# Initial credits on the output, store and low-rank handshake semaphores, with every wait on them rebased

A Trainium2 kernel in raw Bass, reviewed for correctness before it was run.

## The reference

~~~python
import numpy as np
import jax
import jax.numpy as jnp
def _softmax(x, axis=-1):
    return jax.nn.softmax(x, axis=axis)
def _gelu(x):
    return jax.nn.gelu(x, approximate=True)
def _silu(x):
    return jax.nn.silu(x)
def _sigmoid(x):
    return jax.nn.sigmoid(x)
def _layernorm(x, axis=-1, eps=1e-05):
    m = jnp.mean(x, axis=axis, keepdims=True)
    v = jnp.var(x, axis=axis, keepdims=True)
    return (x - m) / jnp.sqrt(v + eps)
def _scatter_add(tgt, idx, src, axis=0):
    return tgt.at[idx].add(src)
def _segment_sum(src, seg, n):
    return jax.ops.segment_sum(src, seg, n)
kernel_name = 'mk_adaln_ffn_d1_seqx_r2_ff45a4'
def setup_inputs(seed: int=0):
    np.random.seed(seed)
    _w = jnp.asarray
    def _rec_inputs():
        import jax
        import jax.numpy as jnp
        _rk = jax.random.key(seed)
        x = -0.000125 + 0.9999 * jax.random.normal(jax.random.fold_in(_rk, 1), (32, 128, 2048), jnp.float32)
        _lenS = 128 - jax.random.randint(jax.random.fold_in(_rk, 7), (32,), 0, max(1, 128 // 4) + 1, jnp.int32)
        _lenS2 = 128 - jax.random.randint(jax.random.fold_in(_rk, 8), (32,), 0, max(1, 128 // 4) + 1, jnp.int32)
        cond_128 = 0.0061147 + 1.02565 * jax.random.normal(jax.random.fold_in(_rk, 11), (32, 128), jnp.float32)
        fside_S_0 = -0.022604 + 0.987366 * jax.random.normal(jax.random.fold_in(_rk, 12), (128,), jnp.float32)
        return (x, cond_128, fside_S_0)
    x, cond_128, fside_S_0 = _rec_inputs()
    def _L0_cond_setup():
        import jax, jax.numpy as jnp
        import numpy as np
        from jax import lax
        N, C_IN, L = (32, 128, 2048)
        C_OUT, K, GROUPS = (128, 9, 4)
        C_DIM, PAD, STRIDE = (128, 4, 1)
        key = jax.random.key(seed)
        k1, k2, k3, k4, k5 = jax.random.split(key, 5)
        x = jax.random.normal(k1, (N, C_IN, L), dtype=jnp.float32)
        c = jax.random.normal(k2, (N, C_DIM), dtype=jnp.float32)
        weight = jax.random.normal(k3, (C_OUT, C_IN // GROUPS, K), dtype=jnp.float32)
        c_weight = jax.random.normal(k4, (C_OUT, C_DIM), dtype=jnp.float32)
        bias = jax.random.normal(k5, (C_OUT,), dtype=jnp.float32)
        return {'x': x, 'c': c, 'weight': weight, 'c_weight': c_weight, 'bias': bias}
    _L0_cond_all = _L0_cond_setup()
    _L0_cond_in = {k: v for k, v in _L0_cond_all.items() if k in ('weight', 'c_weight')}
    del _L0_cond_all
    def _L0_ffn_setup():
        import jax, jax.numpy as jnp
        import numpy as np
        B, T, D_IN, D_OUT = (8, 1024, 2048, 2048)
        N_LORAS, RANK = (16, 32)
        SCALING = 1.0
        key = jax.random.key(seed)
        ks = jax.random.split(key, 8)
        std = 1.0 / D_IN ** 0.5
        x = jax.random.normal(ks[0], (B, T, D_IN), dtype=jnp.float32)
        idx = jax.random.randint(ks[1], (B,), 0, N_LORAS)
        gate = jax.nn.one_hot(idx, N_LORAS, dtype=jnp.float32)
        kernel = jax.random.normal(ks[2], (D_IN, D_OUT), dtype=jnp.float32) * std
        bias = jnp.zeros((D_OUT,), dtype=jnp.float32)
        lora_A = jax.random.normal(ks[3], (N_LORAS, RANK, D_IN), dtype=jnp.float32) * std
        lora_B = jax.random.normal(ks[4], (N_LORAS, D_OUT, RANK), dtype=jnp.float32) * 0.01
        lora_A_shared = jax.random.normal(ks[5], (RANK, D_IN), dtype=jnp.float32) * std
        lora_B_shared = jax.random.normal(ks[6], (D_OUT, RANK), dtype=jnp.float32) * 0.01
        return {'x': x, 'gate': gate, 'kernel': kernel, 'bias': bias, 'lora_A': lora_A, 'lora_B': lora_B, 'lora_A_shared': lora_A_shared, 'lora_B_shared': lora_B_shared}
    _L0_ffn_all = _L0_ffn_setup()
    _L0_ffn_in = {k: v for k, v in _L0_ffn_all.items() if k in ('gate', 'kernel', 'bias', 'lora_A', 'lora_B', 'lora_A_shared', 'lora_B_shared')}
    del _L0_ffn_all
    return {'x': x, 'cond_128': cond_128, 'fside_S_0': fside_S_0, 'L0_cond_weight': _L0_cond_in['weight'], 'L0_cond_c_weight': _L0_cond_in['c_weight'], 'L0_ffn_gate': _L0_ffn_in['gate'], 'L0_ffn_kernel': _L0_ffn_in['kernel'], 'L0_ffn_bias': _L0_ffn_in['bias'], 'L0_ffn_lora_A': _L0_ffn_in['lora_A'], 'L0_ffn_lora_B': _L0_ffn_in['lora_B'], 'L0_ffn_lora_A_shared': _L0_ffn_in['lora_A_shared'], 'L0_ffn_lora_B_shared': _L0_ffn_in['lora_B_shared']}
def reference(x, cond_128, fside_S_0, L0_cond_weight, L0_cond_c_weight, L0_ffn_gate, L0_ffn_kernel, L0_ffn_bias, L0_ffn_lora_A, L0_ffn_lora_B, L0_ffn_lora_A_shared, L0_ffn_lora_B_shared):
    import jax
    import jax.numpy as jnp
    def _L0_cond_ref(x, c, weight, c_weight, bias):
        import jax, jax.numpy as jnp
        import numpy as np
        from jax import lax
        N, C_IN, L = (32, 128, 2048)
        C_OUT, K, GROUPS = (128, 9, 4)
        C_DIM, PAD, STRIDE = (128, 4, 1)
        out = lax.conv_general_dilated(x, weight, window_strides=(STRIDE,), padding=[(PAD, PAD)], dimension_numbers=('NCH', 'OIH', 'NCH'), feature_group_count=GROUPS)
        ctx = jnp.einsum('nd,od->no', c, c_weight)
        out = out + ctx[:, :, None] + bias[None, :, None]
        return out
    def _L0_ffn_ref(x, gate, kernel, bias, lora_A, lora_B, lora_A_shared, lora_B_shared):
        import jax, jax.numpy as jnp
        import numpy as np
        B, T, D_IN, D_OUT = (8, 1024, 2048, 2048)
        N_LORAS, RANK = (16, 32)
        SCALING = 1.0
        base_out = jnp.matmul(x, kernel) + bias
        b = gate.shape[0]
        x_flat = x.reshape(b, -1, x.shape[-1])
        A_eff = jnp.einsum('bn,nri->bri', gate, lora_A)
        B_eff = jnp.einsum('bn,nor->bor', gate, lora_B)
        Ax = jnp.einsum('bri,bti->btr', A_eff, x_flat)
        delta_flat = jnp.einsum('bor,btr->bto', B_eff, Ax)
        Ax_s = jnp.einsum('ri,bti->btr', lora_A_shared, x_flat)
        delta_flat = delta_flat + jnp.einsum('or,btr->bto', lora_B_shared, Ax_s)
        delta = delta_flat.reshape(x.shape[:-1] + (kernel.shape[-1],))
        return base_out + (SCALING * delta).astype(base_out.dtype)
    x = x + _L0_ffn_ref(_L0_cond_ref(x, cond_128, L0_cond_weight, L0_cond_c_weight, fside_S_0), L0_ffn_gate, L0_ffn_kernel, L0_ffn_bias, L0_ffn_lora_A, L0_ffn_lora_B, L0_ffn_lora_A_shared, L0_ffn_lora_B_shared)
    return x
_drawn_inputs = setup_inputs
def setup_inputs(seed=0):
    import zlib
    import numpy as np
    out = dict(_drawn_inputs(seed))
    spreads = {'L0_ffn_bias': (0.0, 0.8)}
    factors = {}
    for name, (base, spread) in spreads.items():
        noise = np.random.default_rng([zlib.crc32(name.encode()), seed]).standard_normal(out[name].shape)
        drawn = base * np.exp(spread * noise) if base else spread * noise
        out[name] = jnp.asarray(drawn.astype(out[name].dtype))
    for name, factor in factors.items():
        out[name] = (out[name] * factor).astype(out[name].dtype)
    return out
~~~

## The kernel before

This version passed the check below.

~~~python
from contextlib import ExitStack
import concourse.bass as bass
from concourse import mybir
F32 = mybir.dt.float32
F32R = mybir.dt.float32r
ALU = mybir.AluOpType
AX_X = mybir.AxisListType.X
P = 128
NS, CH, L = 32, 128, 2048
GR, TAPS, PAD = 4, 9, 4
GC = CH // GR
S4 = 4
HALF = L // 2
NQ = HALF // S4
QC = NQ // P
NCH = HALF // P
XW = HALF + PAD
XQ = NQ + 2
MB = L // 512
NB, RANK, NL = 8, 32, 16
SPB = NS // NB
R2 = 2 * RANK
TILES = 2 * NS
def build(nc, x, cond, conv_bias, conv_w, c_weight, gate, W, ffn_bias, lora_A, lora_B, lora_As, lora_Bs, out):
    mixed_A = nc.dram_tensor("mixed_A", (2, P, NCH, NB * RANK), F32, kind="Internal").ap()
    shared_A = nc.dram_tensor("shared_A", (P, 2 * NCH, RANK), F32, kind="Internal").ap()
    mixed_B = nc.dram_tensor("mixed_B", (NB * RANK, L), F32, kind="Internal").ap()
    shared_B = nc.dram_tensor("shared_B", (RANK, L), F32, kind="Internal").ap()
    partial_ax = nc.dram_tensor("partial_ax", (NS, R2, P), F32, kind="Internal").ap()
    with ExitStack() as ctx:
        def sb(name, shape, dt=F32):
            return ctx.enter_context(nc.sbuf_tensor(name, shape, dt))
        def sem(name):
            return ctx.enter_context(nc.semaphore(name))
        w_hi = sb("w_hi", [P, NCH, L], F32R)
        w_lo = sb("w_lo", [P, NCH, L], F32R)
        y_t = sb("y_t", [P, NCH, 2, P], F32R)
        stage = sb("stage", [P, 2, L])
        x_raw = sb("x_raw", [P, 4, XW])
        cv_xq = sb("cv_xq", [P, GR * NQ + GR * XQ])
        x_hi = sb("x_hi", [P, GR, XQ], F32R)
        x_lo = sb("x_lo", [P, GR, XQ], F32R)
        cw_hi = sb("cw_hi", [P, 3, GR, P], F32R)
        cw_lo = sb("cw_lo", [P, 3, GR, P], F32R)
        b_mat = sb("b_mat", [P, L])
        w_raw = sb("w_raw", [P, L])
        a_raw = sb("a_raw", [P, NCH, R2])
        a_parts = sb("a_parts", [P, NCH, 2 * R2], F32R)
        ident = sb("ident", [P, P])
        ax_tmp = sb("ax_tmp", [R2, 2 * P])
        ax = sb("ax", [P, P])
        ax_prev = sb("ax_prev", [R2, P])
        ctx_bias = sb("ctx_bias", [P, NS, GR])
        bias_col = sb("bias_col", [P, GR])
        gate_sb = sb("gate_sb", [NB, NL])
        rep = sb("rep", [P, RANK])
        gate_col = sb("gate_col", [P, NL // 4 * NB])
        acc = ctx.enter_context(nc.psum_tensor("acc", [P, MB, 512], F32))
        cps = ctx.enter_context(nc.psum_tensor("cps", [P, 4, 512], F32))
        conv_out = cv_xq[:, 0:GR * NQ].rearrange("p (g q) -> p g q", g=GR)
        x_quads = cv_xq[:, GR * NQ:].rearrange("p (g q) -> p g q", g=GR)
        w_stage = [w_raw, b_mat]
        x_flat = x_raw[:].rearrange("p s w -> p (s w)")
        y_f32 = y_t[:].bitcast(F32)
        y_hi_out = y_t[:, :, 0, :].rearrange("p k (g o) -> p g k o", g=GR)
        y_lo_out = y_t[:, :, 1, :].rearrange("p k (g o) -> p g k o", g=GR)
        y_hi_in = y_f32[:, :, 0, :].rearrange("p k (g o) -> p g k o", g=GR)
        conv_ps = cps[:, 0:2, :].rearrange("p a (g q) -> p (a g) q", q=NQ)
        turn_ps = cps[:, 2:4, :].rearrange("p a (g k) -> p (a g) k", k=NQ)
        turned = turn_ps.rearrange("p g (k o) -> p g k o", o=GC)
        ax_ps = cps[:, 2, 0:2 * P]
        W_v = W.rearrange("(h c q s) m -> h c s q m", h=2, c=QC, s=S4)
        wpad = cv_xq[:, 0:15 * GC].rearrange("p (k i) -> p k i", i=GC)
        cwT4 = cv_xq[:, 480:992]
        condT = cv_xq[:, 992:1024]
        bt = cv_xq[:, 0:1024]
        a_stage = cv_xq[:, 0:1024]
        G = cv_xq[:, 1024:2048]
        wraw = b_mat[:, 0:GC * TAPS].rearrange("p (i k) -> p k i", k=TAPS)
        cw_raw = b_mat[:, 288:416]
        cond_raw = b_mat[0:NS, 416:544]
        gate_exp = a_raw[0:NB].rearrange("p a b -> p (a b)")
        b_stage = a_raw[:].rearrange("p a b -> p (a b)")
        loraA_buf = [stage[:, 0, :], stage[:, 1, :], x_flat[:, 0:2048], x_flat[:, 2048:4096]]
        loraB_buf = [loraA_buf[1], loraA_buf[2], loraA_buf[3], loraA_buf[0]]
        As_raw = stage[0:RANK, 0, :]
        Bs_raw = stage[:, 1, 0:512]
        Bs_out = stage[:, 1, 512:1024]
        as_stage = cv_xq[:, 0:512]
        small_in = sem("small_in")
        la_raw_in = [sem(f"la_raw_in{i}") for i in range(4)]
        lb_raw_in = [sem(f"lb_raw_in{i}") for i in range(4)]
        as_raw_in = sem("as_raw_in")
        bs_raw_in = sem("bs_raw_in")
        id_ready = sem("id_ready")
        wpad_zero = sem("wpad_zero")
        wpad_ready = sem("wpad_ready")
        gexp_ready = sem("gexp_ready")
        rep_ready = sem("rep_ready")
        cwt_done = sem("cwt_done")
        ctxt_done = sem("ctxt_done")
        ctxt_ready = sem("ctxt_ready")
        gcol_done = sem("gcol_done")
        gcol_ready = sem("gcol_ready")
        ctx_done = sem("ctx_done")
        ctx_ready = sem("ctx_ready")
        g_ready = sem("g_ready")
        cw_hi_ready = sem("cw_hi_ready")
        cw_lo_ready = sem("cw_lo_ready")
        amix_done = sem("amix_done")
        amix_copied = sem("amix_copied")
        amix_out = sem("amix_out")
        as_done = sem("as_done")
        as_copied = sem("as_copied")
        as_out = sem("as_out")
        bt_done = sem("bt_done")
        bt_ready = sem("bt_ready")
        bmix_done = sem("bmix_done")
        bmix_copied = sem("bmix_copied")
        bmix_out = sem("bmix_out")
        bs_done = sem("bs_done")
        bs_copied = sem("bs_copied")
        bs_out = sem("bs_out")
        edge_zero = sem("edge_zero")
        w_in = [sem("w_in0"), sem("w_in1")]
        w_hi_ready = sem("w_hi_ready")
        w_lo_ready = sem("w_lo_ready")
        w_chunk_used = sem("w_chunk_used")
        x_in = [sem(f"x_in{i}") for i in range(4)]
        xq_act = sem("xq_act")
        xq_dve = sem("xq_dve")
        x_hi_ready = sem("x_hi_ready")
        x_lo_ready = sem("x_lo_ready")
        conv_done = sem("conv_done")
        conv_copied = sem("conv_copied")
        turn_done = sem("turn_done")
        y_hi_ready = sem("y_hi_ready")
        y_lo_ready = sem("y_lo_ready")
        a_in = sem("a_in")
        as_in = sem("as_in")
        a_hi_ready = sem("a_hi_ready")
        a_lo_ready = sem("a_lo_ready")
        ax_done = sem("ax_done")
        ax_upper = sem("ax_upper")
        ax_sum = sem("ax_sum")
        ax_ready = sem("ax_ready")
        ax_stored = sem("ax_stored")
        axp_in = sem("axp_in")
        bs_in = sem("bs_in")
        b_in = sem("b_in")
        ffn_done = sem("ffn_done")
        out_dve = sem("out_dve")
        out_act = sem("out_act")
        stored = [sem("stored0"), sem("stored1")]
        part_in = [sem("part_in0"), sem("part_in1")]
        pre_added = sem("pre_added")
        def phases(eng, step):
            for ph in range(2):
                with eng.Fori(0, NB - 1) as i:
                    for j in range(SPB):
                        step(i, ph, j)
                for j in range(SPB):
                    step(NB - 1, ph, j)
        def load_x(eng, n, ph, slot):
            src = x[n][:, 0:XW] if ph == 0 else x[n][:, L - XW:L]
            eng.dma_start(x_raw[:, slot, :], src).then_inc(x_in[slot], 16)
        block = ctx.enter_context(nc.Block())
        @block.sync
        def _(sp):
            sp.dma_start(b_mat[:, 0:GC * TAPS], conv_w.rearrange("o i k -> o (i k)")).then_inc(small_in, 16)
            sp.dma_start(cw_raw, c_weight).then_inc(small_in, 16)
            sp.dma_start(cond_raw, cond).then_inc(small_in, 16)
            sp.dma_start(gate_sb[:], gate).then_inc(small_in, 16)
            with nc.allow_non_contiguous_dma(reason="128 bias values, one per partition"):
                for s in range(S4):
                    sp.dma_start(bias_col[s * GC:(s + 1) * GC, :],
                                 conv_bias.rearrange("(g o) -> o g", g=GR)).then_inc(small_in, 16)
            for k in range(4):
                sp.dma_start(loraA_buf[k], lora_A[4 * k:4 * k + 4].rearrange("n r l -> (n r) l")).then_inc(la_raw_in[k], 16)
            for k in range(4):
                sp.wait_ge(amix_copied, k + 1)
                sp.dma_start(mixed_A[k // 2, :, 4 * (k % 2):4 * (k % 2) + 4, :],
                             a_stage.rearrange("p (k n) -> p k n", k=4)).then_inc(amix_out, 16)
                if k == 3:
                    sp.dma_start(As_raw, lora_As).then_inc(as_raw_in, 16)
            def load_lora_B(k):
                for m in range(4):
                    sp.dma_start(loraB_buf[k][:, 512 * m:512 * m + 512].rearrange("p (n r) -> p n r", r=RANK),
                                 lora_B[:, (4 * k + m) * P:(4 * k + m + 1) * P, :].rearrange("n p r -> p n r")
                                 ).then_inc(lb_raw_in[k], 16)
            for k in range(3):
                load_lora_B(k)
            sp.wait_ge(as_done, 1)
            load_lora_B(3)
            sp.wait_ge(as_copied, 1)
            sp.dma_start(shared_A, as_stage.rearrange("p (k r) -> p k r", r=RANK)).then_inc(as_out, 16)
            for k in range(8):
                sp.wait_ge(bmix_copied, k + 1)
                sp.dma_start(mixed_B.rearrange("(t p) m -> p t m", p=P)[:, :, 256 * k:256 * k + 256],
                             b_stage.rearrange("p (t m) -> p t m", t=2)).then_inc(bmix_out, 16)
                if k == 1:
                    sp.dma_start(Bs_raw.rearrange("p (k r) -> p k r", r=RANK),
                                 lora_Bs.rearrange("(k p) r -> p k r", p=P)).then_inc(bs_raw_in, 16)
                if k == 3:
                    load_x(sp, 0, 0, 0)
                if k == 5:
                    load_x(sp, 1, 0, 1)
                    load_x(sp, 2, 0, 2)
            sp.wait_ge(bs_copied, 1)
            for k in range(4):
                sp.dma_start(shared_B.rearrange("r (j k m) -> k r j m", k=4, m=P)[k],
                             Bs_out[k * RANK:(k + 1) * RANK].rearrange("r (j m) -> r j m", m=P)).then_inc(bs_out, 16)
            sp.wait_ge(amix_out, 64)
            sp.wait_ge(as_out, 16)
            sp.wait_ge(bmix_out, 128)
            sp.dma_start(a_raw[:, :, RANK:R2], shared_A[:, 0:NCH, :]).then_inc(as_in, 16)
            sp.dma_start(a_raw[:, :, 0:RANK], mixed_A[0, :, :, 0:RANK]).then_inc(a_in, 16)
            def step(i, ph, j):
                t = 32 * ph + 4 * i + j
                n = 4 * i + j
                last = type(i) is int
                if ph == 1 and not (last and j == 3):
                    sp.wait_ge(stored[(j + 1) % 2], 16 * (16 * ph + 2 * i + (j + 1) // 2))
                sp.wait_ge(out_dve, t)
                if not (last and j >= 1):
                    load_x(sp, n + 3, ph, (j + 3) % 4)
                elif ph == 0:
                    load_x(sp, j - 1, 1, (j + 3) % 4)
                if ph == 0:
                    sp.wait_ge(ax_ready, t + 1)
                    sp.dma_start(partial_ax[n], ax[0:R2, :]).then_inc(ax_stored, 16)
                elif not (last and j == 3):
                    sp.wait_ge(ax_ready, t + 1)
                    sp.dma_start(ax_prev[:], partial_ax[n + 1]).then_inc(axp_in, 16)
                    sp.dma_start(stage[:, (j + 1) % 2, :], out[n + 1]).then_inc(part_in[(j + 1) % 2], 16)
                if ph == 1 and j == 0:
                    sp.dma_start(b_mat[0:RANK, :], mixed_B.rearrange("(b r) m -> b r m", r=RANK)[i]).then_inc(b_in, 16)
                if j == 0 and not (last and ph == 1):
                    sp.wait_ge(a_lo_ready, 8 * ph + i + 1)
                    if last:
                        sp.dma_start(a_raw[:, :, RANK:R2], shared_A[:, NCH:2 * NCH, :]).then_inc(as_in, 16)
                        sp.dma_start(a_raw[:, :, 0:RANK], mixed_A[1, :, :, 0:RANK]).then_inc(a_in, 16)
                    else:
                        sp.dma_start(a_raw[:, :, 0:RANK],
                                     mixed_A[ph].rearrange("p k (b r) -> b p k r", r=RANK)[i + 1]).then_inc(a_in, 16)
                sp.wait_ge(out_dve, t + 1)
                if ph == 0:
                    sp.wait_ge(out_act, t + 1)
                sp.dma_start(out[n], stage[:, j % 2, :]).then_inc(stored[j % 2], 16)
                if ph == 0 and last and j == 3:
                    sp.wait_ge(stored[0], 16 * 16)
                    sp.dma_start(stage[:, 0, :], out[0]).then_inc(part_in[0], 16)
                    sp.wait_ge(ax_stored, 16 * NS)
                    sp.dma_start(ax_prev[:], partial_ax[0]).then_inc(axp_in, 16)
                    sp.wait_ge(w_lo_ready, 2 * NCH)
                    sp.wait_ge(bs_out, 64)
                    sp.dma_start(b_mat[RANK:R2, :], shared_B).then_inc(bs_in, 16)
                    sp.dma_start(b_mat[R2:R2 + 1, :], ffn_bias.rearrange("(a m) -> a m", a=1)).then_inc(bs_in, 16)
            phases(sp, step)
            sp.wait_ge(stored[0], 16 * NS)
            sp.wait_ge(stored[1], 16 * NS)
        @block.gpsimd
        def _(pool):
            nc.gpsimd.memset(ident[:], 0.0).then_inc(id_ready, 1)
            pool.wait_ge(id_ready, 1)
            nc.gpsimd.affine_select(out=ident[:], in_=ident[:], compare_op=ALU.not_equal, fill=1.0, base=0,
                                    pattern=[[-1, P]], channel_multiplier=1).then_inc(id_ready, 1)
            pool.wait_ge(id_ready, 2)
            nc.gpsimd.memset(ax[R2:R2 + 1, :], 1.0).then_inc(id_ready, 1)
            pool.wait_ge(id_ready, 3)
            def step(i, ph, j):
                t = 4 * i + j
                pool.wait_ge(x_in[j], 16 * (8 + i + 1))
                pool.wait_ge(part_in[j % 2], 16 * (2 * i + j // 2 + 1))
                nc.gpsimd.tensor_tensor(stage[:, j % 2, HALF:L], stage[:, j % 2, HALF:L],
                                        x_raw[:, j, PAD:XW], ALU.add).then_inc(pre_added, 1)
            with pool.Fori(0, NB) as i:
                for j in range(SPB):
                    step(i, 1, j)
        @block.scalar
        def _(act):
            def load_w(k):
                if k >= 2:
                    act.wait_ge(w_lo_ready, k - 1)
                act.dma_start(w_stage[k % 2][:], W_v[k // NCH, k % NCH // S4, k % S4]).then_inc(w_in[k % 2], 16)
            def split_w(k):
                act.wait_ge(w_in[k % 2], 16 * (k // 2 + 1))
                if k == 2 * NCH - 1:
                    act.wait_ge(ffn_done, NS)
                elif k >= NCH:
                    act.wait_ge(w_chunk_used, k % NCH + 1)
                nc.scalar.copy(w_hi[:, k % NCH, :], w_stage[k % 2][:]).then_inc(w_hi_ready, 1)
            def x_rearrange(slot, in_value, t_plus_1, ph, first=False):
                act.wait_ge(x_in[slot], in_value)
                if not first:
                    act.wait_ge(x_lo_ready, t_plus_1 - 1)
                else:
                    act.wait_ge(edge_zero, 1)
                for g in range(2):
                    for r in range(S4):
                        ins = nc.scalar.copy(x_quads[r * GC:(r + 1) * GC, g, 1 - ph:1 - ph + NQ + 1],
                                             x_raw[g * GC:(g + 1) * GC, slot, r:XW:S4])
                ins.then_inc(xq_act, 1)
            def x_split(t_plus_1, first=False):
                act.wait_ge(xq_act, t_plus_1)
                act.wait_ge(xq_dve, t_plus_1)
                if not first:
                    act.wait_ge(conv_done, t_plus_1 - 1)
                nc.scalar.copy(x_hi[:], x_quads).then_inc(x_hi_ready, 1)
            def y_split(t_plus_1):
                act.wait_ge(turn_done, t_plus_1)
                nc.scalar.copy(y_hi_out, turned).then_inc(y_hi_ready, 1)
            def a_split(k_plus_1, as_value):
                act.wait_ge(a_in, 16 * k_plus_1)
                act.wait_ge(as_in, as_value)
                nc.scalar.copy(a_parts[:, :, 0:R2], a_raw[:]).then_inc(a_hi_ready, 1)
            load_w(0)
            act.wait_ge(cwt_done, 1)
            for d in range(3):
                ins = nc.scalar.copy(cw_hi[:, d].rearrange("p g (s o) -> p s g o", s=S4),
                                     cps[:, d, :].rearrange("p (s g o) -> p s g o", s=S4, g=GR))
            ins.then_inc(cw_hi_ready, 1)
            act.wait_ge(ctxt_done, 1)
            load_w(1)
            for k in range(NCH):
                split_w(k)
                if k + 2 < NCH:
                    load_w(k + 2)
            for k in range(8):
                act.wait_ge(bt_done, k + 1)
                if k == 0:
                    act.wait_ge(amix_out, 64)
                    act.wait_ge(as_out, 16)
                else:
                    act.wait_ge(bmix_done, k)
                nc.scalar.copy(bt, acc[:, 0:2, :].rearrange("p a n -> p (a n)")).then_inc(bt_ready, 1)
            x_rearrange(0, 16, 1, 0, first=True)
            x_split(1, first=True)
            x_rearrange(1, 16, 2, 0)
            x_split(2)
            y_split(1)
            a_split(1, 16)
            def step(i, ph, j):
                t = 32 * ph + 4 * i + j
                last = type(i) is int
                act.wait_ge(ax_done, t + 1)
                act.wait_ge(ax_ready, t)
                nc.scalar.copy(ax_tmp[:], ax_ps[R2:P, :]).then_inc(ax_upper, 1)
                if ph == 0 and last and j == 2:
                    load_w(NCH)
                    load_w(NCH + 1)
                more = not (ph == 1 and last)
                if more or j < 2:
                    nph = 1 if last and j >= 2 else ph
                    x_rearrange((j + 2) % 4, 16 * (8 * ph + i + (j + 2) // 4 + 1), t + 3, nph)
                    x_split(t + 3)
                if j == 3 and more:
                    a_split(8 * ph + i + 2, 32 if last or ph == 1 else 16)
                if ph == 0 and last and j == 3:
                    for k in range(NCH, 2 * NCH):
                        split_w(k)
                        if k + 2 < 2 * NCH:
                            load_w(k + 2)
                if ph == 0:
                    act.wait_ge(ffn_done, t + 1)
                    act.wait_ge(stored[j % 2], 16 * (2 * i + j // 2))
                    nc.scalar.copy(stage[:, j % 2, HALF:L], acc[:, 2:4, :].rearrange("p a n -> p (a n)")
                                   ).then_inc(out_act, 1)
                if more or j < 3:
                    y_split(t + 2)
            phases(act, step)
        @block.vector
        def _(dve):
            V = nc.vector
            def split_w(k):
                dve.wait_ge(w_hi_ready, k + 1)
                V.tensor_tensor(w_lo[:, k % NCH, :], w_stage[k % 2][:], w_hi[:, k % NCH, :].bitcast(F32),
                                ALU.subtract).then_inc(w_lo_ready, 1)
            def x_rearrange(slot, in_value, t_plus_1, ph, first=False):
                dve.wait_ge(x_in[slot], in_value)
                if not first:
                    dve.wait_ge(x_hi_ready, t_plus_1 - 1)
                    dve.wait_ge(x_lo_ready, t_plus_1 - 1)
                for g in range(2, GR):
                    for r in range(S4):
                        ins = V.tensor_copy(x_quads[r * GC:(r + 1) * GC, g, 1 - ph:1 - ph + NQ + 1],
                                            x_raw[g * GC:(g + 1) * GC, slot, r:XW:S4])
                ins.then_inc(xq_dve, 1)
            def x_split(t_plus_1):
                dve.wait_ge(xq_dve, t_plus_1)
                dve.wait_ge(x_hi_ready, t_plus_1)
                V.tensor_tensor(x_lo[:], x_quads, x_hi[:].bitcast(F32), ALU.subtract).then_inc(x_lo_ready, 1)
            def conv_copy(n, t_plus_1):
                dve.wait_ge(conv_done, t_plus_1)
                bias = ctx_bias[:, n, :].unsqueeze(2).to_broadcast([P, GR, NQ])
                V.tensor_tensor(conv_out, conv_ps, bias, ALU.add).then_inc(conv_copied, 1)
            def y_split(t_plus_1):
                dve.wait_ge(y_hi_ready, t_plus_1)
                V.tensor_tensor(y_lo_out, turned, y_hi_in, ALU.subtract).then_inc(y_lo_ready, 1)
            def a_split(k_plus_1):
                dve.wait_ge(a_hi_ready, k_plus_1)
                V.tensor_tensor(a_parts[:, :, R2:2 * R2], a_raw[:], a_parts[:, :, 0:R2].bitcast(F32),
                                ALU.subtract).then_inc(a_lo_ready, 1)
            V.memset(wpad, 0.0).then_inc(wpad_zero, 1)
            dve.wait_ge(small_in, 16 * 8)
            dve.wait_ge(wpad_zero, 1)
            V.tensor_copy(wpad[:, 3:3 + TAPS, :], wraw).then_inc(wpad_ready, 1)
            V.tensor_copy(gate_exp.rearrange("b (n r) -> b n r", r=RANK),
                          gate_sb[:].unsqueeze(2).to_broadcast([NB, NL, RANK])).then_inc(gexp_ready, 1)
            dve.wait_ge(id_ready, 2)
            V.tensor_reduce(rep[:], ident[:].rearrange("p (a r) -> p r a", r=RANK), AX_X, ALU.add).then_inc(rep_ready, 1)
            dve.wait_ge(ctxt_done, 1)
            V.tensor_copy(cwT4.rearrange("p (g s o) -> p g s o", g=GR, s=S4),
                          acc[:, 0, 0:CH].rearrange("p (g o) -> p g o", g=GR).unsqueeze(2).to_broadcast([P, GR, S4, GC])
                          ).then_inc(ctxt_ready, 1)
            V.tensor_copy(condT, acc[:, 0, CH:CH + NS]).then_inc(ctxt_ready, 1)
            dve.wait_ge(gcol_done, 1)
            V.tensor_copy(gate_col[:], acc[:, 1, 0:32]).then_inc(gcol_ready, 1)
            dve.wait_ge(gcol_ready, 1)
            dve.wait_ge(rep_ready, 1)
            V.tensor_tensor(G.rearrange("p (c r) -> p c r", r=RANK),
                            gate_col[:].unsqueeze(2).to_broadcast([P, 32, RANK]),
                            rep[:].unsqueeze(1).to_broadcast([P, 32, RANK]), ALU.mult).then_inc(g_ready, 1)
            dve.wait_ge(ctx_done, 1)
            V.tensor_tensor(ctx_bias[:].rearrange("p n g -> p g n"),
                            acc[:, 2, 0:P].rearrange("p (g n) -> p g n", g=GR),
                            bias_col[:].unsqueeze(2).to_broadcast([P, GR, NS]), ALU.add).then_inc(ctx_ready, 1)
            dve.wait_ge(cw_hi_ready, 1)
            for d in range(3):
                ins = V.tensor_tensor(cw_lo[:, d].rearrange("p g (s o) -> p s g o", s=S4),
                                      cps[:, d, :].rearrange("p (s g o) -> p s g o", s=S4, g=GR),
                                      cw_hi[:, d].bitcast(F32).rearrange("p g (s o) -> p s g o", s=S4), ALU.subtract)
            ins.then_inc(cw_lo_ready, 1)
            for k in range(4):
                split_w(k)
            for k in range(4):
                dve.wait_ge(amix_done, k + 1)
                if k:
                    dve.wait_ge(amix_out, 16 * k)
                else:
                    dve.wait_ge(ctx_done, 1)
                V.tensor_copy(a_stage, cps[:, 2 * (k % 2):2 * (k % 2) + 2, :].rearrange("p a n -> p (a n)")
                              ).then_inc(amix_copied, 1)
                split_w(4 + k)
            dve.wait_ge(as_done, 1)
            dve.wait_ge(amix_out, 64)
            V.tensor_copy(as_stage, acc[:, 3, :]).then_inc(as_copied, 1)
            for k in range(8):
                dve.wait_ge(bmix_done, k + 1)
                if k:
                    dve.wait_ge(bmix_out, 16 * k)
                V.tensor_copy(b_stage, cps[:, k % 2, :]).then_inc(bmix_copied, 1)
            dve.wait_ge(bs_done, 1)
            V.tensor_copy(Bs_out, acc[:, 2, :]).then_inc(bs_copied, 1)
            V.memset(x_quads[:, :, 0:1], 0.0).then_inc(edge_zero, 1)
            x_rearrange(0, 16, 1, 0, first=True)
            dve.wait_ge(edge_zero, 1)
            x_split(1)
            x_rearrange(1, 16, 2, 0)
            dve.wait_ge(conv_done, 1)
            x_split(2)
            conv_copy(0, 1)
            y_split(1)
            a_split(1)
            def step(i, ph, j):
                t = 32 * ph + 4 * i + j
                n = 4 * i + j
                last = type(i) is int
                more = not (ph == 1 and last)
                if more or j < 3:
                    conv_copy((n + 1) if not (last and j == 3) else 0, t + 2)
                dve.wait_ge(ax_upper, t + 1)
                V.tensor_tensor(ax_tmp[:], ax_ps[0:R2, :], ax_tmp[:], ALU.add).then_inc(ax_sum, 1)
                dve.wait_ge(ax_sum, t + 1 if ph == 0 else NS + 2 * n + 1)
                if ph == 0:
                    dve.wait_ge(ax_stored, 16 * t)
                    V.tensor_tensor(ax[0:R2, :], ax_tmp[:, 0:P], ax_tmp[:, P:2 * P], ALU.add).then_inc(ax_ready, 1)
                else:
                    V.tensor_tensor(ax_tmp[:, 0:P], ax_tmp[:, 0:P], ax_tmp[:, P:2 * P], ALU.add).then_inc(ax_sum, 1)
                    dve.wait_ge(axp_in, 16 * (4 * i + j + 1))
                    dve.wait_ge(ax_stored, 16 * NS)
                    dve.wait_ge(ax_sum, NS + 2 * (4 * i + j) + 2)
                    V.tensor_tensor(ax[0:R2, :], ax_tmp[:, 0:P], ax_prev[:], ALU.add).then_inc(ax_ready, 1)
                if more or j < 2:
                    nph = 1 if last and j >= 2 else ph
                    if ph == 0 and last and j == 2:
                        dve.wait_ge(x_hi_ready, t + 2)
                        dve.wait_ge(x_lo_ready, t + 2)
                        V.memset(x_quads[:, :, XQ - 1:XQ], 0.0).then_inc(edge_zero, 1)
                    x_rearrange((j + 2) % 4, 16 * (8 * ph + i + (j + 2) // 4 + 1), t + 3, nph)
                    if ph == 0 and last and j == 2:
                        dve.wait_ge(edge_zero, 2)
                    x_split(t + 3)
                if j == 3 and more:
                    a_split(8 * ph + i + 2)
                if ph == 0 and last and j == 3:
                    for k in range(NCH, 2 * NCH):
                        split_w(k)
                dve.wait_ge(ffn_done, t + 1)
                if ph == 0:
                    dve.wait_ge(stored[j % 2], 16 * (2 * i + j // 2))
                    V.tensor_tensor(stage[:, j % 2, 0:HALF], acc[:, 0:2, :].rearrange("p a n -> p (a n)"),
                                    x_raw[:, j, 0:HALF], ALU.add).then_inc(out_dve, 1)
                else:
                    dve.wait_ge(pre_added, 4 * i + j + 1)
                    V.tensor_tensor(stage[:, j % 2, :], acc[:].rearrange("p a n -> p (a n)"), stage[:, j % 2, :],
                                    ALU.add).then_inc(out_dve, 1)
                if more or j < 3:
                    y_split(t + 2)
            phases(dve, step)
        @block.tensor
        def _(pe):
            T = nc.tensor
            def conv(t_plus_1):
                pe.wait_ge(x_lo_ready, t_plus_1)
                for g in range(GR):
                    n = 0
                    for d in range(3):
                        for wt, xt in ((cw_hi, x_hi), (cw_hi, x_lo), (cw_lo, x_hi)):
                            ins = T.matmul(conv_ps[:, g, :], wt[:, d, g, :], xt[:, g, d:d + NQ],
                                           start=(n == 0), stop=(n == 8))
                            n += 1
                ins.then_inc(conv_done, 1)
            def turn(t_plus_1):
                pe.wait_ge(conv_copied, t_plus_1)
                for g in range(GR):
                    for c in range(QC):
                        ins = T.transpose(turn_ps[:, g, c * P:(c + 1) * P], conv_out[:, g, c * P:(c + 1) * P],
                                          ident[:])
                ins.then_inc(turn_done, 1)
            pe.wait_ge(id_ready, 3)
            pe.wait_ge(wpad_ready, 1)
            wp = wpad.rearrange("p k i -> p (k i)")
            for d in range(3):
                for s in range(S4):
                    k0 = (4 * d + 3 - s) * GC
                    ins = T.transpose(cps[:, d, s * P:(s + 1) * P], wp[:, k0:k0 + P], ident[:])
            ins.then_inc(cwt_done, 1)
            pe.wait_ge(small_in, 16 * 8)
            T.transpose(acc[:, 0, 0:CH], cw_raw, ident[:])
            T.transpose(acc[:, 0, CH:CH + NS], cond_raw, ident[0:NS, 0:NS]).then_inc(ctxt_done, 1)
            pe.wait_ge(gexp_ready, 1)
            for k in range(4):
                ins = T.matmul(acc[:, 1, k * NB:(k + 1) * NB], gate_exp[:, k * P:(k + 1) * P], ident[0:NB, 0:NB],
                               start=True, stop=True)
            ins.then_inc(gcol_done, 1)
            pe.wait_ge(ctxt_ready, 2)
            for g in range(GR):
                ins = T.matmul(acc[:, 2, g * NS:(g + 1) * NS], cwT4[:, g * P:(g + 1) * P], condT, start=True, stop=True)
            ins.then_inc(ctx_done, 1)
            pe.wait_ge(g_ready, 1)
            pe.wait_ge(cw_lo_ready, 1)
            for k in range(4):
                pe.wait_ge(la_raw_in[k], 16)
            for k in range(4):
                if k >= 2:
                    pe.wait_ge(amix_copied, k - 1)
                for c in range(4):
                    ch = 4 * k + c
                    l0 = ch // S4 * 512 + ch % S4
                    dst = cps[:, 2 * (k % 2) + c // 2, (c % 2) * 256:(c % 2) * 256 + 256]
                    for b in range(4):
                        ins = T.matmul(dst, loraA_buf[b][:, l0:l0 + 509:S4], G[:, b * 256:(b + 1) * 256],
                                       start=(b == 0), stop=(b == 3))
                ins.then_inc(amix_done, 1)
            pe.wait_ge(as_raw_in, 16)
            for ch in range(2 * NCH):
                l0 = ch // S4 * 512 + ch % S4
                ins = T.transpose(acc[:, 3, ch * RANK:(ch + 1) * RANK], As_raw[:, l0:l0 + 509:S4], ident[0:RANK, 0:RANK])
            ins.then_inc(as_done, 1)
            pe.wait_ge(amix_copied, 4)
            for k in range(8):
                pe.wait_ge(lb_raw_in[k // 2], 64)
                if k:
                    pe.wait_ge(bt_ready, k)
                else:
                    pe.wait_ge(gcol_ready, 1)
                for b in range(4):
                    for m in range(2):
                        raw = loraB_buf[k // 2][:, (2 * (k % 2) + m) * 512 + b * P:(2 * (k % 2) + m) * 512 + (b + 1) * P]
                        col = b * 256 + m * P
                        ins = T.transpose(acc[:, col // 512, col % 512:col % 512 + P], raw, ident[:])
                ins.then_inc(bt_done, 1)
                pe.wait_ge(bt_ready, k + 1)
                if k >= 2:
                    pe.wait_ge(bmix_copied, k - 1)
                for h in range(2):
                    for b in range(4):
                        ins = T.matmul(cps[:, k % 2, h * 256:(h + 1) * 256], G[:, b * 256 + h * P:b * 256 + (h + 1) * P],
                                       bt[:, b * 256:(b + 1) * 256], start=(b == 0), stop=(b == 3))
                ins.then_inc(bmix_done, 1)
            pe.wait_ge(bs_raw_in, 16)
            for k in range(4):
                ins = T.transpose(acc[:, 2, k * P:(k + 1) * P], Bs_raw[:, k * P:(k + 1) * P], ident[:])
            ins.then_inc(bs_done, 1)
            pe.wait_ge(bmix_copied, 8)
            conv(1)
            turn(1)
            conv(2)
            def step(i, ph, j):
                t = 32 * ph + 4 * i + j
                last = type(i) is int
                more = not (ph == 1 and last)
                if j == 0:
                    pe.wait_ge(a_lo_ready, 8 * ph + i + 1)
                pe.wait_ge(y_lo_ready, t + 1)
                for ch in range(NCH):
                    ins = T.matmul(ax_ps, a_parts[:, ch, :], y_t[:, ch].rearrange("p h r -> p (h r)"),
                                   start=(ch == 0), stop=(ch == NCH - 1))
                ins.then_inc(ax_done, 1)
                pe.wait_ge(out_dve, t)
                if ph == 0:
                    pe.wait_ge(out_act, t)
                elif j == 0:
                    pe.wait_ge(out_act, NS)
                for ch in range(NCH):
                    if j == 0:
                        pe.wait_ge(w_lo_ready, NCH * ph + ch + 1)
                    for part, wt in ((0, w_hi), (0, w_lo), (1, w_hi)):
                        for m in range(MB):
                            ins = T.matmul(acc[:, m, :], y_t[:, ch, part, :], wt[:, ch, m * 512:(m + 1) * 512],
                                           start=(ch == 0 and part == 0 and wt is w_hi),
                                           stop=(ph == 0 and ch == NCH - 1 and part == 1))
                    if ph == 0 and last and j == 3:
                        if ch < NCH - 1:
                            ins.then_inc(w_chunk_used, 1)
                if ph == 0:
                    ins.then_inc(ffn_done, 1)
                else:
                    pe.wait_ge(ax_ready, t + 1)
                    if j == 0:
                        pe.wait_ge(bs_in, 32)
                        pe.wait_ge(b_in, 16 * (i + 1))
                    for m in range(MB):
                        ins = T.matmul(acc[:, m, :], ax[0:R2 + 1, :], b_mat[0:R2 + 1, m * 512:(m + 1) * 512],
                                       start=False, stop=True)
                    ins.then_inc(ffn_done, 1)
                if more or j < 3:
                    pe.wait_ge(ax_ready, t + 1)
                    turn(t + 2)
                if more or j < 2:
                    conv(t + 3)
            phases(pe, step)
INPUTS = ["x", "cond_128", "fside_S_0", "L0_cond_weight", "L0_cond_c_weight", "L0_ffn_gate", "L0_ffn_kernel",
          "L0_ffn_bias", "L0_ffn_lora_A", "L0_ffn_lora_B", "L0_ffn_lora_A_shared", "L0_ffn_lora_B_shared"]
def kernel(**inputs):
    import numpy as np
    import concourse.bacc as bacc
    from concourse.bass_utils import run_bass_kernel_spmd
    nc = bacc.Bacc("TRN2", target_bir_lowering=False, num_devices=1, dynamic_dma_scratch_size=1024)
    arrays, aps = {}, []
    for name in INPUTS:
        a = np.ascontiguousarray(inputs[name])
        arrays[f"in_{name}"] = a
        aps.append(nc.dram_tensor(f"in_{name}", a.shape, mybir.dt.from_np(a.dtype), kind="ExternalInput").ap())
    out = nc.dram_tensor("out", (NS, CH, L), F32, kind="ExternalOutput").ap()
    build(nc, *aps, out)
    r = run_bass_kernel_spmd(nc, [arrays], core_ids=[0])
    return r.results[0]["out"]
~~~

## The change

The change gives five handshakes (`stored`, `ax_stored`, `out_act`, `out_dve`, `ax_ready`) one starting credit, so that the first trip waits for a positive value like every later trip. Each credit is posted at the head of the stream of the engine that later raises the same semaphore: SP for the store semaphores, ACT for `out_act`, DVE for `out_dve` and `ax_ready`. Every threshold on these semaphores moves up by `CREDIT`, or by `16 * CREDIT` where DMAs do the counting. The unused `TILES` constant goes away, and the arithmetic, buffers and schedule stay as they were.

~~~diff
--- before.py
+++ after.py
@@ -19,9 +19,9 @@
 MB = L // 512
 NB, RANK, NL = 8, 32, 16
 SPB = NS // NB
 R2 = 2 * RANK
-TILES = 2 * NS
+CREDIT = 1
 def build(nc, x, cond, conv_bias, conv_w, c_weight, gate, W, ffn_bias, lora_A, lora_B, lora_As, lora_Bs, out):
     mixed_A = nc.dram_tensor("mixed_A", (2, P, NCH, NB * RANK), F32, kind="Internal").ap()
     shared_A = nc.dram_tensor("shared_A", (P, 2 * NCH, RANK), F32, kind="Internal").ap()
     mixed_B = nc.dram_tensor("mixed_B", (NB * RANK, L), F32, kind="Internal").ap()
@@ -153,8 +153,11 @@
         out_act = sem("out_act")
         stored = [sem("stored0"), sem("stored1")]
         part_in = [sem("part_in0"), sem("part_in1")]
         pre_added = sem("pre_added")
+        def credit(eng, *sems_and_steps):
+            for s, n in sems_and_steps:
+                eng.sem_inc(s, n)
         def phases(eng, step):
             for ph in range(2):
                 with eng.Fori(0, NB - 1) as i:
                     for j in range(SPB):
@@ -166,8 +169,9 @@
             eng.dma_start(x_raw[:, slot, :], src).then_inc(x_in[slot], 16)
         block = ctx.enter_context(nc.Block())
         @block.sync
         def _(sp):
+            credit(sp, (stored[0], 16), (stored[1], 16), (ax_stored, 16))
             sp.dma_start(b_mat[:, 0:GC * TAPS], conv_w.rearrange("o i k -> o (i k)")).then_inc(small_in, 16)
             sp.dma_start(cw_raw, c_weight).then_inc(small_in, 16)
             sp.dma_start(cond_raw, cond).then_inc(small_in, 16)
             sp.dma_start(gate_sb[:], gate).then_inc(small_in, 16)
@@ -219,19 +223,19 @@
                 t = 32 * ph + 4 * i + j
                 n = 4 * i + j
                 last = type(i) is int
                 if ph == 1 and not (last and j == 3):
-                    sp.wait_ge(stored[(j + 1) % 2], 16 * (16 * ph + 2 * i + (j + 1) // 2))
-                sp.wait_ge(out_dve, t)
+                    sp.wait_ge(stored[(j + 1) % 2], 16 * (CREDIT + 16 * ph + 2 * i + (j + 1) // 2))
+                sp.wait_ge(out_dve, CREDIT + t)
                 if not (last and j >= 1):
                     load_x(sp, n + 3, ph, (j + 3) % 4)
                 elif ph == 0:
                     load_x(sp, j - 1, 1, (j + 3) % 4)
                 if ph == 0:
-                    sp.wait_ge(ax_ready, t + 1)
+                    sp.wait_ge(ax_ready, CREDIT + t + 1)
                     sp.dma_start(partial_ax[n], ax[0:R2, :]).then_inc(ax_stored, 16)
                 elif not (last and j == 3):
-                    sp.wait_ge(ax_ready, t + 1)
+                    sp.wait_ge(ax_ready, CREDIT + t + 1)
                     sp.dma_start(ax_prev[:], partial_ax[n + 1]).then_inc(axp_in, 16)
                     sp.dma_start(stage[:, (j + 1) % 2, :], out[n + 1]).then_inc(part_in[(j + 1) % 2], 16)
                 if ph == 1 and j == 0:
                     sp.dma_start(b_mat[0:RANK, :], mixed_B.rearrange("(b r) m -> b r m", r=RANK)[i]).then_inc(b_in, 16)
@@ -242,24 +246,24 @@
                         sp.dma_start(a_raw[:, :, 0:RANK], mixed_A[1, :, :, 0:RANK]).then_inc(a_in, 16)
                     else:
                         sp.dma_start(a_raw[:, :, 0:RANK],
                                      mixed_A[ph].rearrange("p k (b r) -> b p k r", r=RANK)[i + 1]).then_inc(a_in, 16)
-                sp.wait_ge(out_dve, t + 1)
+                sp.wait_ge(out_dve, CREDIT + t + 1)
                 if ph == 0:
-                    sp.wait_ge(out_act, t + 1)
+                    sp.wait_ge(out_act, CREDIT + t + 1)
                 sp.dma_start(out[n], stage[:, j % 2, :]).then_inc(stored[j % 2], 16)
                 if ph == 0 and last and j == 3:
-                    sp.wait_ge(stored[0], 16 * 16)
+                    sp.wait_ge(stored[0], 16 * (CREDIT + 16))
                     sp.dma_start(stage[:, 0, :], out[0]).then_inc(part_in[0], 16)
-                    sp.wait_ge(ax_stored, 16 * NS)
+                    sp.wait_ge(ax_stored, 16 * (CREDIT + NS))
                     sp.dma_start(ax_prev[:], partial_ax[0]).then_inc(axp_in, 16)
                     sp.wait_ge(w_lo_ready, 2 * NCH)
                     sp.wait_ge(bs_out, 64)
                     sp.dma_start(b_mat[RANK:R2, :], shared_B).then_inc(bs_in, 16)
                     sp.dma_start(b_mat[R2:R2 + 1, :], ffn_bias.rearrange("(a m) -> a m", a=1)).then_inc(bs_in, 16)
             phases(sp, step)
-            sp.wait_ge(stored[0], 16 * NS)
-            sp.wait_ge(stored[1], 16 * NS)
+            sp.wait_ge(stored[0], 16 * (CREDIT + NS))
+            sp.wait_ge(stored[1], 16 * (CREDIT + NS))
         @block.gpsimd
         def _(pool):
             nc.gpsimd.memset(ident[:], 0.0).then_inc(id_ready, 1)
             pool.wait_ge(id_ready, 1)
@@ -278,8 +282,9 @@
                 for j in range(SPB):
                     step(i, 1, j)
         @block.scalar
         def _(act):
+            credit(act, (out_act, 1))
             def load_w(k):
                 if k >= 2:
                     act.wait_ge(w_lo_ready, k - 1)
                 act.dma_start(w_stage[k % 2][:], W_v[k // NCH, k % NCH // S4, k % S4]).then_inc(w_in[k % 2], 16)
@@ -343,9 +348,9 @@
             def step(i, ph, j):
                 t = 32 * ph + 4 * i + j
                 last = type(i) is int
                 act.wait_ge(ax_done, t + 1)
-                act.wait_ge(ax_ready, t)
+                act.wait_ge(ax_ready, CREDIT + t)
                 nc.scalar.copy(ax_tmp[:], ax_ps[R2:P, :]).then_inc(ax_upper, 1)
                 if ph == 0 and last and j == 2:
                     load_w(NCH)
                     load_w(NCH + 1)
@@ -362,16 +367,17 @@
                         if k + 2 < 2 * NCH:
                             load_w(k + 2)
                 if ph == 0:
                     act.wait_ge(ffn_done, t + 1)
-                    act.wait_ge(stored[j % 2], 16 * (2 * i + j // 2))
+                    act.wait_ge(stored[j % 2], 16 * (CREDIT + 2 * i + j // 2))
                     nc.scalar.copy(stage[:, j % 2, HALF:L], acc[:, 2:4, :].rearrange("p a n -> p (a n)")
                                    ).then_inc(out_act, 1)
                 if more or j < 3:
                     y_split(t + 2)
             phases(act, step)
         @block.vector
         def _(dve):
+            credit(dve, (out_dve, 1), (ax_ready, 1))
             V = nc.vector
             def split_w(k):
                 dve.wait_ge(w_hi_ready, k + 1)
                 V.tensor_tensor(w_lo[:, k % NCH, :], w_stage[k % 2][:], w_hi[:, k % NCH, :].bitcast(F32),
@@ -472,14 +478,14 @@
                 dve.wait_ge(ax_upper, t + 1)
                 V.tensor_tensor(ax_tmp[:], ax_ps[0:R2, :], ax_tmp[:], ALU.add).then_inc(ax_sum, 1)
                 dve.wait_ge(ax_sum, t + 1 if ph == 0 else NS + 2 * n + 1)
                 if ph == 0:
-                    dve.wait_ge(ax_stored, 16 * t)
+                    dve.wait_ge(ax_stored, 16 * (CREDIT + t))
                     V.tensor_tensor(ax[0:R2, :], ax_tmp[:, 0:P], ax_tmp[:, P:2 * P], ALU.add).then_inc(ax_ready, 1)
                 else:
                     V.tensor_tensor(ax_tmp[:, 0:P], ax_tmp[:, 0:P], ax_tmp[:, P:2 * P], ALU.add).then_inc(ax_sum, 1)
                     dve.wait_ge(axp_in, 16 * (4 * i + j + 1))
-                    dve.wait_ge(ax_stored, 16 * NS)
+                    dve.wait_ge(ax_stored, 16 * (CREDIT + NS))
                     dve.wait_ge(ax_sum, NS + 2 * (4 * i + j) + 2)
                     V.tensor_tensor(ax[0:R2, :], ax_tmp[:, 0:P], ax_prev[:], ALU.add).then_inc(ax_ready, 1)
                 if more or j < 2:
                     nph = 1 if last and j >= 2 else ph
@@ -497,9 +503,9 @@
                     for k in range(NCH, 2 * NCH):
                         split_w(k)
                 dve.wait_ge(ffn_done, t + 1)
                 if ph == 0:
-                    dve.wait_ge(stored[j % 2], 16 * (2 * i + j // 2))
+                    dve.wait_ge(stored[j % 2], 16 * (CREDIT + 2 * i + j // 2))
                     V.tensor_tensor(stage[:, j % 2, 0:HALF], acc[:, 0:2, :].rearrange("p a n -> p (a n)"),
                                     x_raw[:, j, 0:HALF], ALU.add).then_inc(out_dve, 1)
                 else:
                     dve.wait_ge(pre_added, 4 * i + j + 1)
@@ -607,13 +613,13 @@
                 for ch in range(NCH):
                     ins = T.matmul(ax_ps, a_parts[:, ch, :], y_t[:, ch].rearrange("p h r -> p (h r)"),
                                    start=(ch == 0), stop=(ch == NCH - 1))
                 ins.then_inc(ax_done, 1)
-                pe.wait_ge(out_dve, t)
+                pe.wait_ge(out_dve, CREDIT + t)
                 if ph == 0:
-                    pe.wait_ge(out_act, t)
+                    pe.wait_ge(out_act, CREDIT + t)
                 elif j == 0:
-                    pe.wait_ge(out_act, NS)
+                    pe.wait_ge(out_act, CREDIT + NS)
                 for ch in range(NCH):
                     if j == 0:
                         pe.wait_ge(w_lo_ready, NCH * ph + ch + 1)
                     for part, wt in ((0, w_hi), (0, w_lo), (1, w_hi)):
@@ -626,18 +632,18 @@
                             ins.then_inc(w_chunk_used, 1)
                 if ph == 0:
                     ins.then_inc(ffn_done, 1)
                 else:
-                    pe.wait_ge(ax_ready, t + 1)
+                    pe.wait_ge(ax_ready, CREDIT + t + 1)
                     if j == 0:
                         pe.wait_ge(bs_in, 32)
                         pe.wait_ge(b_in, 16 * (i + 1))
                     for m in range(MB):
                         ins = T.matmul(acc[:, m, :], ax[0:R2 + 1, :], b_mat[0:R2 + 1, m * 512:(m + 1) * 512],
                                        start=False, stop=True)
                     ins.then_inc(ffn_done, 1)
                 if more or j < 3:
-                    pe.wait_ge(ax_ready, t + 1)
+                    pe.wait_ge(ax_ready, CREDIT + t + 1)
                     turn(t + 2)
                 if more or j < 2:
                     conv(t + 3)
             phases(pe, step)
~~~

## The check

The check is the build for the chip, then a run in the instruction-level simulator with its race detector on. The run must end, and the outputs must be finite and agree with the reference within bounds. The ways it can end:

A. it passes
B. a data race: two accesses to the same memory (SBUF, PSUM or DRAM) that nothing orders, a PSUM bank conflict among them
C. a semaphore race: a wait that different increments can meet, or an increment or clear that is not ordered with a wait and can change what the wait sees
D. deadlock or hang: instructions wait on each other for ever, whether the build finds the cycle, the simulator stops, or the run times out
E. NaN or inf turns up in an output or on the way
F. wrong values: finite, but they differ from the reference by more than the check allows
G. a read of memory that was never written or still holds another tile's data, or an access out of bounds
H. the build refuses the kernel: no space, an operand or instruction that the hardware rules do not allow, or a check of the builder such as low-precision accumulation
I. the chip stops the program with an error

## The review, before the run

The edit moves no operand and no instruction of the data path. It can break in three ways: a wait left on the old scale, a credit not ordered with later increments, or a refusal of the standalone increment.

**Every wait on the five semaphores**
- `stored`: six wait sites were found.
  - SP's phase 1 reload is `16 * (CREDIT + 16 * ph + 2 * i + (j + 1) // 2)`.
  - The phase turn is `16 * (CREDIT + 16)`.
  - The two final waits are `16 * (CREDIT + NS)`.
  - ACT and DVE in phase 0 use `16 * (CREDIT + 2 * i + j // 2)`.
- `ax_stored`: SP waits for `16 * (CREDIT + NS)`. DVE waits for `16 * (CREDIT + t)` in phase 0 and `16 * (CREDIT + NS)` in phase 1.
- `out_dve`: SP waits for `CREDIT + t` and `CREDIT + t + 1`, and PE for `CREDIT + t`.
- `out_act`: SP waits for `CREDIT + t + 1`. PE waits for `CREDIT + t`, and for `CREDIT + NS` in phase 1.
- `ax_ready`: two SP waits, one ACT wait and two PE waits, all shifted.
- No wait stays on the old scale. A missed one would release a tile early and race on `stage`, `acc` or `ax`. GpSimd waits only on `id_ready`, `x_in` and `part_in`, which gained no credit.

**Totals**
- `stored[0]` and `stored[1]` each see 16 stores per phase: 16 + 32·16 = 528 = 16·(1 + 32). The final waits are exact.
- `ax_stored` ends at 16 + 32·16 = 528, equal to `16 * (CREDIT + NS)`.
- `out_dve` and `ax_ready` end at 1 + 64 = 65. The largest wait on each is at t = 63: 1 + 63 + 1 = 65.
- `out_act` ends at 33. PE's phase 1 wait is 33, and SP's last phase 0 wait is 1 + 31 + 1 = 33.

**Trip by trip**
- At t = 0, ACT and DVE wait for `stored[0]` at 16, which the credit meets.
- At j = 1 both wait for `stored[1]` at 16, again the credit.
- At j = 2 they wait for `stored[0]` at 32, so the store of tile 0 must have landed before `stage[:, 0]` is written again. This is the old guard.
- In phase 0 PE at tile t waits for `out_dve` and `out_act` at 1 + t, so `acc` has been read for tile t − 1 before it is overwritten.
- `ax` is rewritten in phase 0 only after `ax_stored` reaches 16·(1 + t), which means t stores are complete.

**Order of the credits**
- DVE and ACT post theirs before their first instruction, and later increments come from the same engine in order.
- SP posts 16 before it issues any DMA, so the store DMAs on those semaphores follow it in SP's stream. The first store also follows `out_dve` and `out_act`, whose producers waited for the credit.
- No DMA completion can stand in for the credit at the first wait.

**Deadlock**: no credit sits behind a wait, since each `credit(...)` call is the first line of its block function. The dependency graph is otherwise unchanged.

**Index expressions**: `CREDIT + t` and `CREDIT + ... + 2 * i` put an int before a loop value. The old `32 * ph + 4 * i + j` did the same.

**Data, numerics, memory**: tiles, PSUM banks, access patterns, matmul flags and float32r splits are untouched. The earlier pass carries over.

**Least trust**: `credit(sp, (stored[0], 16), (stored[1], 16), (ax_stored, 16))`. These three semaphores now take a sequencer increment as well as DMA increments. The Trainium skill's page "DMA: Bandwidth & Descriptors" asks for a dedicated DMA semaphore that is 0 at its first DMA use, and here it is 16. The counting still works, because the credit is a whole 16 and precedes the first issue. A builder rule, or a detector that treats SP and its DMA queue as separate sources, could still object. The code also shows no earlier use of `sem_inc`.

Chances: A 66%, B 3%, C 13%, D 4%, E 1%, F 1%, G 1%, H 10%, I 1%.

Forecast: A

## The result

The version passed the check.

## Which parts matter

Each of these was run through the same check:

- the change without its part at lines 170 to 233 (from `sp.dma_start(b_mat[:, 0:GC * TAPS], conv_w.rearrange("o i k -> o (i k)`) of the kernel before: read memory that it had not written, or went out of bounds ("RuntimeError: Attempt to read data for sbuf tensor ax (id: 22) accessed memory that's uninitialized")
- the change without its part at lines 246 to 282 (from `sp.wait_ge(out_dve, t + 1)`) of the kernel before: deadlocked ("DeadlockException: Deadlock detected! / simulate(): machine quiescent with 5 timeline(s) still parked — deadlock: /   core 0 I-2098: parked on SemWait { wait: SyncWait { sync_type: semaphore, id: 173, ant_name: Some("out_act"), wait_mode: sem_ge_reg, wait_value: None, wait_reg: Some("PE_tmp_2085") }, receive_overhead_ns: 12 }")
- the change without its part at lines 611 to 639 (from `pe.wait_ge(out_dve, t)`) of the kernel before: failed with a data race ("PsumBankConflict: PSUM bank conflict (core 0): PE WRITE(cps) and the earlier DVE READ(cps) both use PSUM bank 6, partitions 0-31, and nothing orders them: the earlier instruction is DVE instruction #58 and engine PE is only synchronized with DVE instructions through #57. Two engines may not access one 2048-byte PSUM bank within the same 32-partition quadrant at the same time, reads included and whether or not their bytes overlap (here partitions 0-63 on DVE and 0-127 on PE): the bank is one single-ported RAM per partition and the hardware does not arbitr")

## Why

Each wait on the five handshakes (six semaphores, as `stored` is a pair) is paired with a credit and a shift of the same size, so every wait asks for the same real event as before. The three left-out runs show what happens when the two halves are parted.

**`ax_ready` on SP.** DVE posts one with `credit(dve, (out_dve, 1), (ax_ready, 1))`. SP then waits with `sp.wait_ge(ax_ready, CREDIT + t + 1)`, which is 2 at t = 0. Only DVE's add into `ax[0:R2, :]` gives the second count. With the part at 170 to 233 left out, SP's credits are missing and its wait is again `t + 1`, or 1, which DVE's credit already meets. SP then starts the `partial_ax[0]` store from rows that nothing has written; only row `R2` had its memset. The run stopped with "Attempt to read data for sbuf tensor ax (id: 22) accessed memory that's uninitialized".

**`out_act` on PE and ACT.** In PE's step, `pe.wait_ge(out_act, CREDIT + t)` comes before the FFN matmuls, and those raise `ffn_done`. In ACT's step, `act.wait_ge(ffn_done, t + 1)` comes before the copy that raises `out_act`. At t = 0 PE needs 1, so only `credit(act, (out_act, 1))` can let it pass. Leaving out the part at 246 to 282 removes that credit: PE waits for ACT's copy and ACT waits for PE's `ffn_done`. The tool reports a wait on `out_act` whose register is named `PE_tmp_2085`. It prints no value, so t = 0 comes from the code.

**`ax_ready` on PE, which guards PSUM.** `cps` bank index 2 holds `ax_ps` and half of `turn_ps`. PE may transpose into it only after DVE has read `ax_ps`, and `pe.wait_ge(ax_ready, CREDIT + t + 1)` before `turn(t + 2)` orders that. With the part at 611 to 639 left out, the credit meets `t + 1` at t = 0. The latest DVE event that the turn then waits for is `conv_copied`.

The tool names DVE instruction #58, with PE synchronised through #57. Counting DVE compute instructions from 1: 12 through `cw_lo`, 24 after the `W` splits and `a_stage` copies, 34 through `Bs_out`, 35 for the edge memset, and 56 through the first `a_split`. So #57 is the first trip's `conv_copy` and #58 is `V.tensor_tensor(ax_tmp[:], ax_ps[0:R2, :], ...)`, whose 64 partitions match "partitions 0-63 on DVE". That the tool numbers this way is inferred from the match.

**DMA-counted semaphores.** The credit is a whole 16, and SP posts it before issuing any DMA. `stored[0]`, `stored[1]` and `ax_stored` each end at 16 + 32·16 = 528, which is `16 * (CREDIT + NS)`. Each next store on one of them follows a wait for the previous one: DVE and ACT wait for `stored[j % 2]` in phase 0, SP waits before each reload of `stage` for phase 1, and DVE waits for `ax_stored` before rewriting `ax`. So partial counts of two stores do not mix.

**Not settled.** No run leaves out only the ACT waits, only the DVE waits or one credit alone. The `out_dve` and `out_act` guards on `acc` were part of the third run, but the PSUM conflict came first. `CREDIT` shifts the waits while the posted amounts are the literals 1 and 16; by the code, `CREDIT = 2` would park PE at t = 0 (not run).

## On a chip

The Trainium skill's page "DMA: Bandwidth & Descriptors" says that a DMA semaphore must be 0 at its first DMA use, whereas `stored` and `ax_stored` hold 16 by then. The pass shows that builder, simulator and race detector accept this; nothing shown tells how a chip takes it.

## The review in hindsight

The forecast was right. The deciding step was the list of all wait sites on the five handshakes with the check that each was shifted, followed by the end totals of 528, 65 and 33 against the largest waits. The left-out runs confirm that this was the right thing to check, since each of the three parts taken out broke the kernel.

The doubt about `credit(sp, ...)` was fair, and the pass closes it for the builder and the detector. The rule about a DMA semaphore starting at 0 stays open for the chip.

There is a real gap. The review said a missed wait "would release a tile early and race on `stage`, `acc` or `ax`". The run with PE's waits left on the old scale failed on `cps` instead, in PSUM bank 6, because `ax_ready` also holds `turn` off the bank that `ax_ps` shares with `turn_ps`. The review listed the two PE waits on `ax_ready` without saying what they protect. It also did not note that `CREDIT` and the posted literals must be changed together.

## What to carry to other kernels

When a semaphore is given a starting count, list every wait on it on every engine and shift all of them. A wait left behind can be met one event early, and a shifted wait without its credit can close a cycle on the first trip. For each wait, name the memory it protects, including a PSUM bank shared by two views. Keep a credit off a semaphore raised by DMAs unless the chip is known to take it: the rule under On a chip asks for 0 at its first DMA use, and the simulator's pass does not settle that. If one is there all the same, as on the semaphores of SP's DMAs here, check that it is the amount by which every wait on it is shifted and comes ahead of the first DMA.
